# A change to a kernel

A Trainium2 kernel in raw Bass. Each change is traced through the code before it is run; then its result is given, and at the end why.

## The inputs

From the reference program:

~~~python
kernel_name = 'mk_adj_preln_d4_adj_r2_645b92'
~~~

The reference program's inputs, by name, type and shape:

~~~text
x: float32 [64, 128, 128]
adj: float32 [64, 128, 128]
L0_gnn_pool_p: float32 [128]
L0_gnn_W_ih: float32 [384, 128]
L0_gnn_W_hh: float32 [384, 128]
L0_gnn_b_ih: float32 [384]
L0_gnn_b_hh: float32 [384]
L0_gnn_W0: float32 [1, 128, 128]
L1_gnn_W_ioux: float32 [256, 128]
L1_gnn_b_ioux: float32 [256]
L1_gnn_W_iouh: float32 [256, 128]
L1_gnn_b_iouh: float32 [256]
L1_gnn_W_coux: float32 [128, 128]
L1_gnn_b_coux: float32 [128]
L1_gnn_W_couh: float32 [128, 128]
L1_gnn_b_couh: float32 [128]
L2_gnn_eps: float32 [1]
L2_gnn_W1: float32 [128, 256]
L2_gnn_b1: float32 [256]
L2_gnn_W2: float32 [256, 128]
L2_gnn_b2: float32 [128]
L3_gnn_W_rel: float32 [128, 128]
L3_gnn_b_rel: float32 [128]
L3_gnn_W_root: float32 [128, 128]
L3_gnn_ln_gamma: float32 [128]
L3_gnn_ln_beta: float32 [128]
~~~

## The kernel

This version passes the check below. Parts that the changes do not touch are left out, as marked.

~~~python
from contextlib import ExitStack
import concourse.bass as bass
from concourse import mybir
F32 = mybir.dt.float32
BF16 = mybir.dt.bfloat16
ALU = mybir.AluOpType
ACT = mybir.ActivationFunctionType
AX_X = mybir.AxisListType.X
P = 128
UN = 4
BLK = 8
GB = P // BLK
PRO = 24
RING = 2 * UN
SB = 4
LAG = 3
BAND = BLK + LAG - 1
LN_EPS = 1e-5
SMALLEST = 2.0 ** -126
def need(eng, sem, count):
    if isinstance(count, int) and count <= 0:
        return
# ... lines 23 to 43 stand in the diff
    if isinstance(t, int):
        return tile[:, t, :]
    return tile[:, bass.ds(t, 1), :].rearrange("p a d -> p (a d)")
def rows(tensor, t):
    if isinstance(t, int):
        return tensor[t, :, :]
    return tensor[bass.ds(t, 1), :, :].rearrange("a n m -> n (a m)")
def graph_layers(nc, d, out):
    x, adj = d["x"], d["adj"]
    T, N, D = x.shape
    NBLK = N // BLK
    NG = T // GB
# ... lines 56 to 60 left out
    with ExitStack() as ctx:
        def sb(name, shape):
            return ctx.enter_context(nc.sbuf_tensor(name, shape, F32))
        def sem(name):
            return ctx.enter_context(nc.semaphore(name))
        banks = [ctx.enter_context(nc.psum_tensor(f"bank{i}", [P, 512], F32)) for i in range(8)]
        ident = sb("ident", [P, P])
        below = sb("below", [P, P])
# ... lines 69 to 71 left out
        early = sb("early", [P, 13 * P + UN * 2 * P])
        w_nat = early[:, 0:13 * P].rearrange("p (i k) -> p i k", k=P)
        w_t = sb("w_t", [P, 13, P])
# ... lines 75 to 91 left out
        far_cols = NG * NG * NG * SB * BLK
        bdiag = sb("bdiag", [P, (SB + 1) * SB // 2 * T * BLK + 3 * far_cols])
        RUN = [(SB - e) * BLK for e in range(SB)]
        bd_near, o = [], 0
        for run in RUN:
            bd_near.append(bdiag[:, o:o + T * run].rearrange("p (g b i) -> p g b i", g=NG, b=GB))
            o += T * run
        bd_far = bdiag[:, o:o + 3 * far_cols].rearrange("p (c g b i) -> p c g b i", c=3, g=GB, b=SB)
# ... lines 100 to 106 left out
        st_a = sb("st_a", [P, UN, 6])
        mv_a = sb("mv_a", [P, UN, 2])
        rs_a = sb("rs_a", [P, UN, 3])
# ... lines 110 to 113 left out
        xa_s = early[:, 13 * P:13 * P + UN * 2 * P].rearrange("p (u n) -> p u n", u=UN)
        w_s = sb("w_s", [P, 2, P])
        r_s = sb("r_s", [P, P])
        z_s = sb("z_s", [P, P])
# ... lines 118 to 120 left out
        zw_s = sb("zw_s", [P, P])
        omz_s = sb("omz_s", [P, P])
        m_s = sb("m_s", [P, P])
        wn_s = sb("wn_s", [P, 2, P])
        st_b = sb("st_b", [P, UN, 6])
        mv_b = sb("mv_b", [P, UN, 2])
        rs_b = sb("rs_b", [P, UN, 3])
        h_b = sb("h_b", [P, UN, D])
        s_const = sem("const_ready")
        s_wload, s_wload3 = sem("weights_loaded"), sem("stage3_weights_loaded")
        s_xload = [sem("x_head_loaded"), sem("x_rest_loaded")]
        s_wt_ps = sem("w_turned")
# ... lines 133 to 139 stand in the diff
        at_ps, at_sb = sem("at_turned"), sem("at_copied")
        stA, mvA, rsA0, rsA = sem("stats_a"), sem("mean_var_a"), sem("var_eps_a"), sem("rstd_a")
        nmA, hA = sem("mean_rstd_a"), sem("h_a_ready")
        sc_done, th_done = sem("score_ready"), sem("tanh_score_ready")
        dv = sem("row_sum_steps")
        sb_ps = sem("score_dinv_spread")
        rk, pick_done = sem("rank_steps"), sem("pick_ready")
        adjn_done = sem("adjn_ready")
        xa_ps, xa_sb = sem("xa_product"), sem("xa_copied")
        r_ps, z_ps, n_ps = sem("r_gate_sum"), sem("z_gate_sum"), sem("n_gate_sum")
        r_done, z_done, n_done = sem("r_ready"), sem("z_ready"), sem("n_ready")
        hn_done, pre_done, zo_done, m_done, w_ready, omz_done = (sem("hn_scaled"), sem("n_input_ready"), sem("zw_ready"),
                                                       sem("omz_n_ready"), sem("w_ready"), sem("omz_ready"))
        wt_ps, wn_sb = sem("w_new_turned"), sem("w_new_copied")
        out_ps, x1_done = sem("layer0_product"), sem("x1_ready")
        mask_done = sem("adjn_masked")
        cleared = sem("block_diagonals_cleared")
        stB, mvB, rsB0, rsB = sem("stats_b"), sem("mean_var_b"), sem("var_eps_b"), sem("rstd_b")
        nmB, hB = sem("mean_rstd_b"), sem("h_b_ready")
        ht_ps, ht_sb = sem("h_b_turned"), sem("h_t_ready")
        bR, bZ, bN, bAT, bSB, bXA, bW, bO = banks
# ... lines 161 to 168 stand in the diff
        rx = sb("rx", [P, T])
        terms = sb("terms", [P, 5, T])
        omz, zx, c_omz, c_zx, xp_a = (terms[:, i, :] for i in range(5))
        fresh = sb("fresh", [P, 2, T])
        t1, p1 = fresh[:, 0, :], fresh[:, 1, :]
        wide = sb("wide", [P, 2 * BLK + 1, T])
        p2, p2_far = wide[:, 0:BLK + 1, :], wide[:, BLK + 1:2 * BLK + 1, :]
        h8 = slots1[:, :, :, :]
        cnt_of = [BLK - 1 - k + (BLK if k >= BLK - LAG else 0) for k in range(BLK)]
        cf_first = [sum(cnt_of[:k]) for k in range(BLK + 1)]
        def cf(k, i):
            o = (cf_first[k] + i) * T
            return first[:, o:o + T]
        coef = early[0:T, 0:N * BAND]
        CHUNKS = N * BAND // P
        cf_turned = wide[:, 0:CHUNKS, :]
        def h32(s):
            tile = early[:, 0:GB * P] if s == 0 else xpb[:, (s - 1) * SB * BLK:s * SB * BLK, :].rearrange("p n b -> p (n b)")
# ... lines 187 to 189 left out
        def mults(n):
            return sum(1 for i in range(n + 1) if wide_rows(i) > 0)
# ... lines 192 to 201 left out
        s_near = [sem(f"near_adj{e}") for e in range(2)]
        s_far = [sem("far_adj"), sem("far_adj_last")]
        s_tp, s_ta = sem("states_turned"), sem("states_copied")
# ... lines 205 to 208 left out
        acc_banks, bank_tr, job_banks = (bAT, bSB), bXA, (bW, bO)
        JOBS = ((4, 1, 1, (0,), 1, 0), (4, 2, 1, (0,), 1, 1), (4, 3, 1, (0,), 1, 2), (4, 4, 1, (0,), 1, 3),
# ... lines 211 to 215 left out
        def even_rows(count):
            return ((0, count),) if count % GB == 0 else ((0, count // GB * GB), (count // GB * GB, count))
        def far_width(window):
            return min(SB * BLK, N - (SB * window + 1) * BLK)
        def near_last(e):
            return min(SB * (e // SB) + SB, NBLK - 1)
        def group_nodes(e):
            return max(0, e * BLK - LAG), min(N, (e + 1) * BLK - LAG)
        def far_nodes(s):
            return max(0, s * SB * BLK - LAG), (s + 1) * SB * BLK - LAG
# ... lines 226 to 258 left out
        X_LOADS = (T - PRO) // UN
# ... lines 260 to 262 left out
        def _(sp):
            sp.dma_start(x_res[:, 0:PRO, :], x[0:PRO, :, :].rearrange("t n d -> n t d")).then_inc(s_xload[0], 16)
# ... lines 265 to 268 left out
            for i, name in ((W_IH, "L0_gnn_W_ih"), (W_HH, "L0_gnn_W_hh"), (W_IX, "L1_gnn_W_ioux"),
# ... lines 270 to 281 left out
            def load_rest(t, q, u, w):
                if isinstance(t, int) and PRO + t * UN < T:
                    some = slice(PRO + t * UN, PRO + (t + 1) * UN)
                    sp.dma_start(x_res[:, some, :], x[some, :, :].rearrange("t n d -> n t d")).then_inc(s_xload[1], 16)
                if isinstance(t, int) and t == PRO - 1:
# ... lines 287 to 294 left out
                    sp.dma_start(dst, src).then_inc(s_wload3, 16)
            def load_adj(t, q, u, w):
                need(sp, at_ps, t - UN + 1)
                need(sp, adjn_done, t - UN + 1)
                src = rows(adj, t)
                sp.dma_start(adj_s[:, u, :], src).then_inc(adj_in[u], 16)
            def store_at(t, q, u, w):
                need(sp, at_sb, t + 1)
                dst = rows(at_scr, t)
                sp.dma_start(dst, pa_s[:, u, 1, :]).then_inc(at_out[u], 16)
            def store_adjn(t, q, u, w):
# ... lines 306 to 312 stand in the diff
            sp.wait_ge(s_wt_sb, 5)
            sp.dma_start(coef[:, 0:(N - 1) * BAND].rearrange("b (n i) -> b n i", i=BAND), band).then_inc(s_cts, 16)
            def load_near(e):
                if e % SB == 0 and e > 0:
                    sp.wait_ge(s_acc, e)
                n0, n1 = group_nodes(e)
                run = (near_last(e) - e) * BLK
                for b in range(GB):
                    src = bass.AP(an_scr.tensor, b * NG * N * N + n0 * N + (e + 1) * BLK,
                                  [[N, n1 - n0], [N * N, NG], [1, run]])
                    sp.dma_start(bd_near[e % SB][b:(n1 - n0) * GB:GB, :, b, 0:run], src).then_inc(s_near[e % 2], 16)
# ... lines 324 to 328 left out
            def store_states(e, count):
                n0, n1 = group_nodes(e)
                sp.wait_ge(s_ta, count)
                sp.dma_start(h_scr[n0:n1, :, :].rearrange("k (b g) d -> (k b) (g d)", g=NG),
                             h8[0:(n1 - n0) * GB, e % SB, :, :].rearrange("p g d -> p (g d)")).then_inc(s_hscr, 16)
# ... lines 334 to 344 left out
            for m in range(NBLK):
                if 0 < m < NBLK - 1:
                    load_near(m)
                for k in range(BLK):
                    n = m * BLK + k
                    if m < NBLK - 1:
# ... lines 351 to 353 left out
                    if k == BLK - LAG:
                        store_states(m, m + 1)
                        if m in (SB - 1, 2 * SB - 1, 3 * SB - 1):
                            s = m // SB
                            n0, n1 = far_nodes(s)
                            sp.wait_ge(s_hscr, 16 * (m + 1))
                            sp.wait_ge(s_zx, s * SB * BLK)
                            sp.wait_ge(out_ps, T)
                            for p0, p1 in even_rows((n1 - n0) * SB):
                                src = bass.AP(h_scr.tensor, n0 * T * D + p0 * GB * D, [[GB * D, p1 - p0], [1, GB * D]])
                                sp.dma_start(h32(s)[p0:p1, :, :].rearrange("p g d -> p (g d)"), src).then_inc(s_h32, 16)
            store_states(NBLK, NBLK + 1)
# ... lines 366 to 369 left out
            def load_x(t, q, u, w):
                need(sp, q_x2, t - UN + 1)
                sp.dma_start(h_in[:, u, :], h_scr[:, t, :] if isinstance(t, int) else
# ... lines 373 to 381 left out
            sp.wait_ge(s_hscr, 16 * (NBLK + 1))
            sp.wait_ge(s_job_read, len(JOBS))
            sp.wait_ge(s_acc, NBLK - 1)
            pipeline(sp, T, [(0, load_x), (0, load_ae), (14, load_ac), (18, store_out)])
# ... lines 386 to 388 left out
        def _(pool):
# ... lines 390 to 392 left out
            g.memset(ident[:, :], 0.0).then_inc(s_const, 1)
            g.memset(below[:, :], -SMALLEST).then_inc(s_const, 1)
            pool.wait_ge(s_const, 4)
            g.affine_select(out=ident[:, :], in_=ident[:, :], compare_op=ALU.not_equal, fill=1.0, base=0,
                            pattern=[[-1, P]], channel_multiplier=1).then_inc(s_const, 1)
            g.affine_select(out=below[:, :], in_=below[:, :], compare_op=ALU.is_gt, fill=0.0, base=0,
# ... lines 399 to 404 left out
            def rstd(mv, ve_sem, mv_sem, out_sem, rs, read=None):
                def step(t, q, u, w):
                    if u % 2 == 0:
                        return
                    if read is not None:
                        need(pool, read, t - UN + 1)
                    two = slice(u - 1, u + 1)
                    need(pool, mv_sem, t + 1)
                    g.tensor_tensor(rs[:, two, 0:1], mv[:, two, 1:2], epsc[:, 0:2].rearrange("p (a b) -> p a b", b=1),
                                    ALU.add).then_inc(ve_sem, 1)
                    need(pool, ve_sem, pairs(q, u))
                    g.tensor_tensor(rs[:, two, 1:2], rs[:, two, 0:1], mhalf[:, 0:2].rearrange("p (a b) -> p a b", b=1),
                                    ALU.pow).then_inc(out_sem, 1)
                return step
# ... lines 419 to 439 stand in the diff
                for b in range(SB):
                    for r0, r1 in even_rows(n1 - n0):
                        src = bass.AP(an_scr.tensor, b * GB * N * N + (n0 + r0) * N + (SB * window + 1) * BLK,
                                      [[N, r1 - r0], [N * N, GB], [1, width]])
                        g.dma_start(bd_far[b + r0 * SB:r1 * SB:SB, slot, :, b, 0:width], src).then_inc(done, 16)
            pool.wait_ge(cleared, 2)
            for u in range(UN):
                pool.wait_ge(s_anout[u], 16 * (T // UN))
            pool.wait_ge(s_cf[BLK - 1], 16)
            load_far(0, 1, s_far[0])
            load_far(0, 2, s_far[0])
            load_far(1, 2, s_far[0])
            pool.wait_ge(s_job_read, 4)
            load_far(0, 3, s_far[0])
            pool.wait_ge(s_job_read, 8)
            load_far(1, 3, s_far[0])
            pool.wait_ge(s_job_read, 12)
            load_far(2, 3, s_far[1])
            pool.wait_ge(s_setp, 5)
            def adj_eps(t, q, u, w):
                need(pool, q_agp, t - UN + 1)
                need(pool, in_ld[u], 32 * (q + 1))
# ... lines 462 to 469 stand in the diff
            pipeline(pool, T, [(1, adj_eps), (1, x2b), (1, r3(0)), (11, r3(2)), (8, r3(1))])
        @block.scalar
        def _(act):
            a = nc.scalar
            a.preload_act_table_set("sigmoid_and_others")
            for c in range(4):
                n = min(4, 13 - 4 * c)
                act.wait_ge(s_wt_ps, c + 1)
                a.activation(w_t[:, 4 * c:4 * c + n, :], banks[c][:, 0:n * P], ACT.Copy).then_inc(s_wt_sb, 1)
            a.activation(bcol[:, :], banks[3][:, P:P + 16], ACT.Copy).then_inc(s_wt_sb, 1)
            act.wait_ge(s_wt_sb, 5)
            a.activation(w_s[:, 0, :], w_t[:, W_0, :], ACT.Copy).then_inc(w_ready, 1)
            act.wait_ge(s_setp, 3)
            act.wait_ge(s_rpn, 1)
            def sig_r(t, q, u, w):
                need(act, r_ps, t + 1)
                need(act, hn_done, t)
                a.activation(r_s[:, :], bR[:, 0:P], ACT.Sigmoid, bias=bias[:, 0:1]).then_inc(r_done, 1)
            def sig_z(t, q, u, w):
                need(act, z_ps, t + 1)
                need(act, zo_done, t)
                a.activation(z_s[:, :], bZ[:, 0:P], ACT.Sigmoid,
                             bias=bias[:, 1:2]).then_inc(z_done, 1)
            def tanh_n(t, q, u, w):
                need(act, pre_done, t + 1)
                need(act, m_done, t)
                a.activation(n_s[:, :], pre_s[:, :], ACT.Tanh, bias=bcol[:, 2:3]).then_inc(n_done, 1)
            def copy_at(t, q, u, w):
# ... lines 498 to 501 left out
            def relu_a(t, q, u, w):
                need(act, xa_ps, t - UN + 1)
                need(act, nmA, q * 2 + u // 2 + 1)
                a.activation(h_a[:, u, :], at(x_res, t), ACT.Relu, bias=rs_a[:, u, 2:3],
                             scale=rs_a[:, u, 1:2]).then_inc(hA, 1)
            def tanh_score(t, q, u, w):
# ... lines 508 to 510 left out
            def copy_xa(t, q, u, w):
                need(act, out_ps, t - UN + 1)
                need(act, xa_ps, t + 1)
                a.activation(xa_s[:, u, :], bXA[:, 0:2 * P], ACT.Copy).then_inc(xa_sb, 1)
            def copy_wn(t, q, u, w):
# ... lines 516 to 518 left out
            def relu_b(t, q, u, w):
                need(act, ht_ps, t - UN + 1)
                need(act, nmB, q * 2 + u // 2 + 1)
                a.activation(h_b[:, u, :], at(x_res, t), ACT.Relu, bias=rs_b[:, u, 2:3],
                             scale=rs_b[:, u, 1:2]).then_inc(hB, 1)
            def copy_ht(t, q, u, w):
                need(act, wt_ps, min(t + 6, T) if isinstance(t, int) else t + 6)
                need(act, ht_ps, t + 1)
                if isinstance(t, int):
                    dst = xh[:, :, :, t:t + 1]
                else:
                    alone(act)
# ... lines 531 to 538 stand in the diff
                act.wait_ge(s_r2p, n + 1)
                a.activation(rg[:, :], bR[:, col:col + T], ACT.Sigmoid, bias=bias[:, 2:3]).then_inc(s_r2, 1)
                need(act, s_zx, n)
                act.wait_ge(s_z2p, n + 1)
                a.activation(zg[:, :], bZ[:, col:col + T], ACT.Sigmoid,
                             bias=bias[:, 3:4]).then_inc(s_z2, 1)
                need(act, s_t1, n)
                a.activation(omz, bZ[:, col:col + T], ACT.Sigmoid, scale=-1.0,
                             bias=bias[:, 5:6]).then_inc(s_omz, 1)
            def copy_states(e):
                n0, n1 = group_nodes(e)
                need(act, s_hscr, 16 * (e - SB + 1))
                need(act, s_acc, SB * (e // SB) if e < NBLK else 0)
                act.wait_ge(s_tp, e + 1)
                a.activation(h8[0:(n1 - n0) * GB, e % SB, :, :], bank_tr[0:(n1 - n0) * GB, :].rearrange(
                    "p (g d) -> p g d", d=P), ACT.Copy).then_inc(s_ta, 1)
            for n in range(N):
# ... lines 556 to 558 left out
                a.activation(hc[:, :], bN[:, k * T:(k + 1) * T], ACT.Tanh, bias=bias[:, 4:5]).then_inc(s_hc, 1)
                if k == BLK - LAG:
                    copy_states(m)
            copy_states(NBLK)
# ... lines 563 to 567 left out
            def copy_agg(t, q, u, w):
                need(act, q_hip, (t - UN + 1) // 2 if isinstance(t, int) else 2 * q + (u // 2) - 1)
# ... lines 570 to 599 left out
            pipeline(act, T, [(5, hidden), (4, copy_agg), (15, copy_y1), (14, turn_g), (3, relu2), (10, relu3),
                              (13, norm_h3)])
        @block.vector
        def _(dve):
# ... lines 604 to 607 left out
                                   op1=ALU.mult, accum_out=pn2[:, :]).then_inc(s_setp, 1)
            dve.wait_ge(s_wt_sb, 5)
            v.tensor_tensor(bias[:, 0:2], bcol[:, 0:2], bcol[:, 3:5], ALU.add)
            v.tensor_tensor(bias[:, 2:4], bcol[:, 6:8], bcol[:, 8:10], ALU.add)
            v.tensor_tensor(bias[:, 4:5], bcol[:, 10:11], bcol[:, 11:12], ALU.add).then_inc(s_setp, 1)
            dve.wait_ge(s_setp, 2)
            v.tensor_scalar(bias[:, 5:6], bias[:, 3:4], -1.0, None, ALU.mult).then_inc(s_setp, 1)
            dve.wait_ge(s_const, 7)
            def spread_of(src, st, st_sem):
                def step(t, q, u, w):
                    v.bn_stats(st[:, u, :], src(t, u)).then_inc(st_sem, 1)
                return step
# ... lines 620 to 627 stand in the diff
            def mean_rstd(mv, rs, rs_sem, h_sem, out_sem):
                def step(t, q, u, w):
                    if u % 2 == 0:
                        return
                    two = slice(u - 1, u + 1)
                    need(dve, h_sem, t - UN + 1)
                    need(dve, rs_sem, pairs(q, u))
                    v.scalar_tensor_tensor(out=rs[:, two, 2:3], in0=mv[:, two, 0:1], scalar=-1.0, in1=rs[:, two, 1:2],
                                           op0=ALU.mult, op1=ALU.mult).then_inc(out_sem, 1)
                return step
            def score_a(t, q, u, w):
                need(dve, hA, t + 1)
                v.scalar_tensor_tensor(out=junk[:, 0, :], in0=h_a[:, u, :], scalar=1.0, in1=p_bc[:, :], op0=ALU.mult,
                                       op1=ALU.mult, accum_out=score[:, u, :]).then_inc(sc_done, 1)
            def stats_a(t, q, u, w):
                if isinstance(t, int):
                    dve.wait_ge(s_xload[t >= PRO], 16 if t < PRO else 16 * X_LOADS)
                elif not xload[0]:
                    dve.wait_ge(s_xload[1], 16 * X_LOADS)
                spread_of(lambda t, u: at(x_res, t), st_a, stA)(t, q, u, w)
            def row_sum(t, q, u, w):
# ... lines 649 to 652 left out
                v.tensor_reduce(dsum[:, u - 1:u + 1, 0:1], adj_s[:, u - 1:u + 1, :], AX_X, ALU.add).then_inc(dv, 1)
            def no_zero(t, q, u, w):
# ... lines 655 to 658 left out
                v.scalar_tensor_tensor(out=d[:, :, 1:2], in0=d[:, :, 0:1], scalar=0.0, in1=d[:, :, 0:1],
                                       op0=ALU.is_equal, op1=ALU.add).then_inc(dv, 1)
            def inverse(t, q, u, w):
# ... lines 662 to 666 left out
            def zero_kept(t, q, u, w):
# ... lines 668 to 674 left out
            def rank(t, q, u, w):
                need(dve, sb_ps, t + 1)
                v.scalar_tensor_tensor(out=junk[:, 1, :], in0=bSB[:, 0:P], scalar=score[:, u, :], in1=below[:, :],
                                       op0=ALU.subtract, op1=ALU.is_gt, accum_out=cnt[:, u, :]).then_inc(rk, 1)
            def scale_adj(t, q, u, w):
# ... lines 680 to 682 left out
            def rank3(t, q, u, w):
# ... lines 684 to 688 left out
            def gate_n(t, q, u, w):
                need(dve, n_ps, t + 1)
                need(dve, r_done, t + 1)
                v.scalar_tensor_tensor(out=hn_s[:, :], in0=bN[:, P:2 * P],
                                       scalar=bcol[:, 5:6], in1=r_s[:, :],
                                       op0=ALU.add, op1=ALU.mult).then_inc(hn_done, 1)
            def gate_n2(t, q, u, w):
                need(dve, hn_done, t + 1)
                v.tensor_tensor(pre_s[:, :], hn_s[:, :], bN[:, 0:P],
                                ALU.add).then_inc(pre_done, 1)
            def new_w(t, q, u, w):
                need(dve, omz_done, t + 1)
                need(dve, n_done, t + 1)
                v.tensor_tensor(m_s[:, :], omz_s[:, :], n_s[:, :], ALU.mult).then_inc(m_done, 1)
            def new_w2(t, q, u, w):
                need(dve, zo_done, t + 1)
                need(dve, wt_ps, t - 1)
                need(dve, m_done, t + 1)
                v.tensor_tensor(w_s[:, (u + 1) % 2, :], m_s[:, :], zw_s[:, :], ALU.add).then_inc(w_ready, 1)
            def x1(t, q, u, w):
                need(dve, out_ps, t + 1)
# ... lines 710 to 723 stand in the diff
                s_cts, 1)
            adds, added = [0], [0]
            def add_rows(to, rows_, done, count):
                n1 = to + rows_.shape[1]
                need(dve, done, count[0])
                v.tensor_tensor(xpb[:, to:n1, :], xpb[:, to:n1, :], rows_, ALU.add).then_inc(done, 1)
                count[0] += 1
            def add_wide(n):
                dve.wait_ge(s_p2, mults(n))
                if n % BLK in (0, 1, BLK - 1):
                    need(dve, s_acc_read, added[0])
# ... lines 735 to 742 left out
            for n in range(N):
# ... lines 744 to 754 left out
                if n < N - 1:
# ... lines 756 to 763 left out
                    v.tensor_tensor(xp_a, xpb[:, n + 1, :], c_zx, ALU.add).then_inc(s_xa, 1)
# ... lines 765 to 770 left out
                    v.tensor_tensor(state_and_next(n), terms[:, 1:5:3, :], fresh[:, :, :], ALU.add).then_inc(s_h, 1)
                else:
# ... lines 773 to 777 left out
                    v.tensor_tensor(h_t[:, n, :], t1, zx, ALU.add).then_inc(s_h, 1)
# ... lines 779 to 790 left out
                for item, (m0, k0, parts, sources, window, quarter) in enumerate(JOBS):
                    if (m0, k0 + parts - 1) == (m, k):
                        first_node, width = (SB * window + 1) * BLK, far_width(window)
                        dst = xpb[:, first_node:first_node + width, quarter:T:SB]
                        dve.wait_ge(s_job, item + 1)
                        need(dve, s_job_read, item)
                        v.tensor_tensor(dst, dst, job_banks[item % 2][:, 0:width * GB].rearrange("p (n b) -> p n b", b=GB),
                                        ALU.add).then_inc(s_job_read, 1)
            dve.wait_ge(s_wload3, 16 * NW3)
            v.tensor_scalar(eps1[:, :], eps1[:, :], 1.0, None, ALU.add).then_inc(s_setp, 1)
            dve.wait_ge(s_setp, 4)
            v.tensor_scalar(eye_eps[:, :], ident[:, :], eps1[:, 0:1], None, ALU.mult).then_inc(s_setp, 1)
            def x2(t, q, u, w):
# ... lines 804 to 806 left out
                v.tensor_tensor(x2_s[:, u, :], at(x_res, t), h_in[:, u, :], ALU.add).then_inc(q_x2, 1)
            def x3(t, q, u, w):
# ... lines 809 to 812 left out
                v.tensor_tensor(x3_s[:, u, :], at(x_res, t), (banks[2], banks[6])[u % 2][:, 0:P],
                                ALU.add).then_inc(q_x3, 1)
            def spread3(i, src, ready):
                def step(t, q, u, w):
                    need(dve, ready, t + 1)
                    v.bn_stats(st3[:, i, u, :], src[:, u, :]).then_inc(q_st[i], 1)
                return step
            def aggregate3(i):
                return aggregate(st3[:, i, :, :], mv3[:, i, :, :], q_st[i], q_mv[i])
            def finish_a(t, q, u, w):
                need(dve, q_cvp, t + 1)
                v.tensor_tensor(cb_s[:, u, :], banks[4 + u % 2][:, P:2 * P], brel_bc[:, :], ALU.add).then_inc(q_cb, 1)
            def finish_b(t, q, u, w):
# ... lines 826 to 828 left out
                v.scalar_tensor_tensor(out=o_s[:, u, :], in0=cb_s[:, u, :], scalar=0.0, in1=at(x_res, t),
                                       op0=ALU.max, op1=ALU.add).then_inc(q_o, 1)
            def x3h(t, q, u, w):
                need(dve, q_h3, t + 1)
                v.tensor_tensor(at(x_res, t), x3_s[:, u, :], h3_s[:, u, :], ALU.add).then_inc(q_x3h, 1)
            def nm3(i, h_sem):
                return mean_rstd(mv3[:, i, :, :], rs3[:, i, :, :], q_rs[i], h_sem, q_nm[i])
            pipeline(dve, T, [(1, x2), (8, x3), (11, x3h), (1, spread3(0, x2_s, q_x2)), (2, nm3(0, q_h2)), (9, nm3(1, q_h3)),
# ... lines 837 to 840 left out
        def _(pe):
            mm, turn = nc.tensor.matmul, nc.tensor.transpose
            pe.wait_ge(s_wload, 16 * NW)
            pe.wait_ge(s_const, 7)
            for i in range(13):
                ins = turn(banks[i // 4][:, (i % 4) * P:(i % 4 + 1) * P], w_nat[:, i, :], ident[:, :])
                if i % 4 == 3:
                    ins.then_inc(s_wt_ps, 1)
            turn(banks[3][:, P:P + 16], b_nat[:, :], ident[0:16, 0:16]).then_inc(s_wt_ps, 1)
            pe.wait_ge(s_wt_sb, 5)
            def add(out_, l, r, start=False):
                return mm(out_, l, r, start=start, stop=True, skip_group_check=True)
            def turn_adj(t, q, u, w):
                need(pe, at_sb, t)
                need(pe, adj_in[u], 16 * (q + 1))
                turn(bAT[:, 0:P], adj_s[:, u, :], ident[:, :]).then_inc(at_ps, 1)
            def spread(t, q, u, w):
                need(pe, adjn_done, t)
                need(pe, sc_done, t + 1)
                need(pe, dv, 4 * pairs(q, u))
                turn(bSB[:, 0:P], score[:, u, :].to_broadcast([P, P]), ident[:, :])
                turn(bSB[:, P:2 * P], dsum[:, u, 3:4].to_broadcast([P, P]), ident[:, :]).then_inc(sb_ps, 1)
            def pick_rows(t, q, u, w):
                need(pe, xa_sb, t)
                need(pe, hA, t + 1)
                need(pe, at_sb, t + 1)
# ... lines 867 to 877 stand in the diff
                add(bN[:, P:2 * P], w_t[:, W_HH + 2, :], w_s[:, u % 2, :]).then_inc(n_ps, 1)
                add(bZ[:, 0:P], w_t[:, W_HH + 1, :], w_s[:, u % 2, :]).then_inc(z_ps, 1)
            def turn_w(t, q, u, w):
                need(pe, wn_sb, t)
                need(pe, ht_sb, t - 5)
                need(pe, w_ready, t + 2)
                turn(bW[:, 0:P], w_s[:, (u + 1) % 2, :], ident[:, :]).then_inc(wt_ps, 1)
            def layer0(t, q, u, w):
                need(pe, x1_done, t)
                need(pe, wn_sb, t + 1)
                mm(bO[:, 0:P], xa_s[:, u, P:2 * P], wn_s[:, u % 2, :], start=True, stop=True).then_inc(out_ps, 1)
            def turn_h(t, q, u, w):
                need(pe, ht_sb, t)
                need(pe, wn_sb, min(t + 5, T) if isinstance(t, int) else t + 5)
                need(pe, hB, t + 1)
                need(pe, mask_done, t + 1)
                turn(bW[:, P:2 * P], h_b[:, u, :], ident[:, :])
                mm(bW[:, 2 * P:3 * P], h_b[:, u, :], ring(w), start=True, stop=True).then_inc(ht_ps, 1)
            def coef_turns(t, q, u, w):
                if isinstance(t, int) and t == T - 1:
                    pe.wait_ge(s_cts, 16)
                    pe.wait_ge(adjn_done, T)
                    pe.wait_ge(at_sb, T)
                    pe.wait_ge(pick_done, T)
                    for c in range(CHUNKS):
# ... lines 903 to 910 stand in the diff
                    j == 0)
            def turn_group(e):
                n0, n1 = group_nodes(e)
                pe.wait_ge(s_h, n1)
                need(pe, s_ta, e)
                for gg in range(NG):
                    ins = turn(bank_tr[0:(n1 - n0) * GB, gg * P:(gg + 1) * P], states[:, n0 * T + gg:n1 * T:NG],
                               ident[:, :])
                ins.then_inc(s_tp, 1)
            def near(e, target, groups):
                n0, n1 = group_nodes(e)
                kk = (n1 - n0) * GB
                cols = slice((target - e - 1) * BLK, (target - e) * BLK)
                for gg in groups:
                    opens = e == (target - 1) // SB * SB and gg == 0
                    if opens:
                        need(pe, s_acc_read, 3 * (target - 2))
                    if opens and target < 3:
                        pe.wait_ge(s_cts, 17)
# ... lines 930 to 946 stand in the diff
                            if 2 in sources:
                                pe.wait_ge(s_far[1], 16 * SB)
                            pe.wait_ge(s_h32, 16 * (max(sources) + 2))
                        for s, i in products[part * len(products) // parts:(part + 1) * len(products) // parts]:
                            n0, n1 = far_nodes(s)
                            kk = (n1 - n0) * SB
                            ins = add(job_banks[item % 2][:, 0:width * GB].rearrange(
                                "p (n b i) -> p i b n", b=SB, i=SB)[:, i, :, :], h32(s)[0:kk, quarter + SB * i, :],
                                bd_far[0:kk, FAR_SLOT[s, window], quarter + SB * i, :, 0:width],
# ... lines 956 to 961 stand in the diff
            pe.wait_ge(pre_done, T)
            own(bR, W_IX, 0, 0)
            own(bZ, W_IX + 1, 0, 0)
            add(bR[:, 0:T], w_t[:, W_IH1, :], xpb[:, 0, :]).then_inc(s_r2p, 1)
            add(bZ[:, 0:T], w_t[:, W_IH1 + 1, :], xpb[:, 0, :]).then_inc(s_z2p, 1)
# ... lines 967 to 1000 stand in the diff
                if k in (1, 3, 5, 7):
                    pe.wait_ge(s_omz, n + 1)
                    own(bZ, W_IX + 1, *((m, k // 2 + 1) if k < BLK - 1 else (m + 1, 0)))
                pe.wait_ge(s_xa, nxt)
                add(r_col, w_t[:, W_IH1, :], xp_a)
                pe.wait_ge(s_p1, nxt)
                add(r_col, w_t[:, W_IH1, :], p1).then_inc(s_r2p, 1)
                pe.wait_ge(s_h, nxt)
                add(z_col, w_t[:, W_IH1 + 1, :], xpb[:, nxt, :]).then_inc(s_z2p, 1)
            turn_group(NBLK)
            pe.wait_ge(s_ta, NBLK + 1)
            pe.wait_ge(s_hc, N)
            pe.wait_ge(s_wload3, 16 * NW3)
            def aggregate(t, q, u, w):
                need(pe, q_ags, t - 1)
                need(pe, q_h2, t + 1)
                need(pe, q_ae, t + 1)
                mm((banks[0], banks[7])[u % 2][:, 0:P], h2_s[:, u, :], ae_s[:, u, :], start=True,
                   stop=True).then_inc(q_agp, 1)
            def mlp_in(t, q, u, w):
# ... lines 1021 to 1025 left out
                mm(banks[1][:, 0:2 * P], w1[:, 0, :], two, start=True, stop=True)
                mm(banks[1][:, 2 * P:4 * P], w1[:, 1, :], two, start=True, stop=True).then_inc(q_hip, 1)
            def mlp_out(t, q, u, w):
                need(pe, q_x3, t - 1)
                need(pe, q_his, 4 * q + 2 * (u // 2) + 2)
                bank = (banks[2], banks[6])[u % 2]
                col = slice((u % 2) * P, (u % 2 + 1) * P)
                mm(bank[:, 0:P], hid_s[:, u // 2, 0, col], w2[:, 0, :], start=True, stop=False)
                mm(bank[:, 0:P], hid_s[:, u // 2, 1, col], w2[:, 1, :], start=False, stop=True).then_inc(q_w2p, 1)
            def turn_n3(t, q, u, w):
                need(pe, q_g3, t)
                need(pe, q_n3, t + 1)
                turn(banks[3][:, 0:P], n3_s[:, u, :], ident[:, :]).then_inc(q_n3p, 1)
            def rel_root(t, q, u, w):
                need(pe, q_cb, t - 1)
                need(pe, q_g3, t + 1)
                add(banks[4 + u % 2][:, 0:2 * P], g3_s[:, u, :], wrr[:, :, :].rearrange("p c n -> p (c n)"),
                    True).then_inc(q_y1p, 1)
            def conv(t, q, u, w):
                need(pe, q_y1, t + 1)
                need(pe, ac_ld[u], 16 * (q + 1))
                add(banks[4 + u % 2][:, P:2 * P], ac_in[:, u, :], y1_s[:, u, :]).then_inc(q_cvp, 1)
            pipeline(pe, T, [(5, mlp_in), (8, mlp_out), (4, aggregate), (15, rel_root), (14, turn_n3), (16, conv)])
# ... lines 1049 to 1067 left out
~~~

## The check

Each version is built for the chip and then run in the instruction-level simulator with its race detector on. The run must end, and the outputs must be finite and agree with the reference within bounds. A version can fail by a data race, a semaphore race, a deadlock, NaN or inf, wrong values, a read of memory that it has not written, or a refusal by the build. The simulator fills memory that was never written with NaN and refuses most reads of bytes that still belong to an earlier tile.

## Change 1, to the kernel above

~~~diff
--- before.py
+++ after.py
@@ -23,21 +23,11 @@
     eng.wait_ge(sem, count)
 def pipeline(eng, total, steps):
     last = max(lag for lag, _ in steps)
-    def one(s, su, q):
+    for s in range(total + last):
         for lag, step in steps:
-            if q is None:
-                t = s - lag
-                if 0 <= t < total:
-                    step(t, t // UN, t % UN, t % RING)
-            else:
-                step(q * UN + (su - lag), q + (su - lag) // UN, (su - lag) % UN, (su - lag) % RING)
-    for s in range(PRO):
-        one(s, 0, None)
-    with eng.Fori(PRO // UN // 2, total // UN // 2) as trip:
-        for su in range(2 * UN):
-            one(None, su, trip * 2)
-    for s in range(total, total + last):
-        one(s, 0, None)
+            t = s - lag
+            if 0 <= t < total:
+                step(t, t // UN, t % UN, t % RING)
 def pairs(q, u):
     return q * 2 + u // 2 + 1
 def at(tile, t):
@@ -133,7 +123,6 @@
         s_wt_sb = sem("w_turned_copied")
         s_setp = sem("setup_vector_step")
         s_rpn = sem("pool_norm_ready")
-        s_alone = sem("lone_wait")
         adj_in = [sem(f"adj_in{i}") for i in range(UN)]
         at_out = [sem(f"at_out{i}") for i in range(UN)]
         s_anout = [sem(f"adjn_stored{i}") for i in range(UN)]
@@ -161,8 +150,6 @@
         def ring(w):
             return slots1[:, w % UN, 2 + w // UN, :]
         W_IH, W_HH, W_0, W_IX, W_IH1, W_CX, W_CH = 0, 3, 6, 7, 9, 11, 12
-        def alone(eng):
-            eng.sem_inc(s_alone, 1)
         rg = sb("rg", [P, T])
         zg = sb("zg", [P, T])
         hc = sb("hc", [P, T])
@@ -306,7 +293,7 @@
                 need(sp, adjn_done, t + 1)
                 dst = rows(an_scr, t)
                 sp.dma_start(dst, an_s[:, u, :]).then_inc(s_anout[u], 16)
-            pipeline(sp, T, [(0, load_adj), (0, load_rest), (4, store_at), (6, store_adjn)])
+            pipeline(sp, T, [(6, store_at), (2, load_adj), (0, load_rest), (6, store_adjn)])
             for u in range(UN):
                 sp.wait_ge(s_anout[u], 16 * (T // UN))
             band = bass.AP(an_scr.tensor, 1, [[N * N, T], [N + 1, N - 1], [1, BAND]])
@@ -419,21 +406,17 @@
             def mask_adj(t, q, u, w):
                 need(pool, ht_ps, t - RING + 1)
                 need(pool, adjn_done, t + 1)
-                if not isinstance(t, int):
-                    alone(pool)
                 g.affine_select(out=ring(w), in_=an_s[:, u, :], compare_op=ALU.is_ge, fill=0.0, base=0,
                                 pattern=[[-1, P]], channel_multiplier=1).then_inc(mask_done, 1)
             def one_minus_z(t, q, u, w):
                 need(pool, m_done, t)
                 need(pool, z_done, t + 1)
-                if not isinstance(t, int):
-                    alone(pool)
                 g.tensor_scalar(omz_s[:, :], z_s[:, :], -1.0, 1.0, ALU.mult, ALU.add).then_inc(omz_done, 1)
             def gate_z(t, q, u, w):
                 need(pool, w_ready, t + 1)
                 g.tensor_tensor(zw_s[:, :], z_s[:, :], w_s[:, u % 2, :], ALU.mult).then_inc(zo_done, 1)
-            pipeline(pool, T, [(8, one_minus_z), (8, gate_z), (2, rstd(mv_a, rsA0, mvA, rsA, rs_a)),
-                               (11, rstd(mv_b, rsB0, mvB, rsB, rs_b, hB)), (7, mask_adj)])
+            pipeline(pool, T, [(8, gate_z), (8, one_minus_z), (11, rstd(mv_b, rsB0, mvB, rsB, rs_b, hB)), (8, mask_adj),
+                               (1, rstd(mv_a, rsA0, mvA, rsA, rs_a, hA))])
             def load_far(s, window, done):
                 n0, n1 = far_nodes(s)
                 slot, width = FAR_SLOT[s, window], far_width(window)
@@ -462,8 +445,6 @@
                 g.tensor_tensor(ae_s[:, u, :], ae_in[:, u, :], eye_eps[:, :], ALU.add).then_inc(q_ae, 1)
             def x2b(t, q, u, w):
                 need(pool, q_x2, t + 1)
-                if not isinstance(t, int):
-                    alone(pool)
                 g.tensor_tensor(at(x_res, t), x2_s[:, u, :], b2_bc[:, :], ALU.add).then_inc(q_x2b, 1)
             def r3(i):
                 return rstd(mv3[:, i, :, :], q_ve[i], q_mv[i], q_rs[i], rs3[:, i, :, :])
@@ -531,8 +512,8 @@
                     dst = xh[:, :, :, bass.ds(t, 1)]
                 a.activation(dst, bW[:, P:3 * P].rearrange("p (c n a) -> p c n a", c=2, a=1),
                              ACT.Copy).then_inc(ht_sb, 1)
-            pipeline(act, T, [(8, sig_r), (8, sig_z), (5, tanh_score), (8, tanh_n), (3, copy_at), (6, copy_xa),
-                              (9, copy_wn), (4, relu_a), (13, relu_b), (14, copy_ht)])
+            pipeline(act, T, [(8, sig_r), (4, copy_at), (8, sig_z), (5, tanh_score), (13, relu_b), (8, tanh_n), (9, copy_wn),
+                              (4, relu_a), (6, copy_xa), (14, copy_ht)])
             def gates(n):
                 col = n % BLK * T
                 need(act, s_rx, n)
@@ -620,8 +601,6 @@
             def aggregate(st, mv, st_sem, mv_sem):
                 def step(t, q, u, w):
                     need(dve, st_sem, t + 1)
-                    if not isinstance(t, int):
-                        alone(dve)
                     v.bn_aggr(mv[:, u, :], st[:, u, :]).then_inc(mv_sem, 1)
                 return step
             xload = [False]
@@ -710,14 +689,11 @@
                 v.tensor_tensor(at(x_res, t), at(x_res, t), bO[:, 0:P], ALU.add).then_inc(x1_done, 1)
             def stats_b(t, q, u, w):
                 need(dve, x1_done, t + 1)
-                if not isinstance(t, int):
-                    alone(dve)
                 spread_of(lambda t, u: at(x_res, t), st_b, stB)(t, q, u, w)
-            pipeline(dve, T, [(8, gate_n), (8, gate_n2), (5, rank), (2, aggregate(st_a, mv_a, stA, mvA)),
-                              (12, mean_rstd(mv_b, rs_b, rsB, hB, nmB)), (8, new_w),
-                              (3, mean_rstd(mv_a, rs_a, rsA, hA, nmA)), (8, new_w2), (3, row_sum),
-                              (5, scale_adj), (10, x1), (3, no_zero), (5, rank3), (1, stats_a), (3, inverse),
-                              (10, stats_b), (4, score_a), (3, zero_kept), (10, aggregate(st_b, mv_b, stB, mvB))])
+            pipeline(dve, T, [(8, gate_n), (0, stats_a), (8, gate_n2), (5, rank), (5, scale_adj), (10, x1), (8, new_w), (3, no_zero),
+                              (0, aggregate(st_a, mv_a, stA, mvA)), (2, mean_rstd(mv_a, rs_a, rsA, hA, nmA)), (8, new_w2),
+                              (3, inverse), (10, stats_b), (4, score_a), (2, row_sum), (3, zero_kept),
+                              (11, mean_rstd(mv_b, rs_b, rsB, hB, nmB)), (10, aggregate(st_b, mv_b, stB, mvB)), (5, rank3)])
             dve.wait_ge(s_ctp, 1)
             v.tensor_copy(cf_turned[:, 0:8, :], bAT[:, :].rearrange("p (c b) -> p c b", b=T))
             v.tensor_copy(cf_turned[:, 8:CHUNKS, :], bSB[:, 0:(CHUNKS - 8) * T].rearrange("p (c b) -> p c b", b=T)).then_inc(
@@ -867,11 +843,12 @@
                 need(pe, pick_done, t + 1)
                 mm(bXA[:, 0:2 * P], h_a[:, u, :], pa_s[:, u, :, :].rearrange("p c n -> p (c n)"),
                    start=True, stop=True).then_inc(xa_ps, 1)
-            def gru_in(t, q, u, w):
-                need(pe, xa_sb, t + 1)
-                for bank, done, w in ((bR, r_done, W_IH), (bZ, z_done, W_IH + 1), (bN, pre_done, W_IH + 2)):
+            def gru_in(bank, done, w_i):
+                def step(t, q, u, w):
+                    need(pe, xa_sb, t + 1)
                     need(pe, done, t)
-                    add(bank[:, 0:P], w_t[:, w, :], xa_s[:, u, 0:P], True)
+                    add(bank[:, 0:P], w_t[:, w_i, :], xa_s[:, u, 0:P], True)
+                return step
             def gru_state(t, q, u, w):
                 need(pe, w_ready, t + 1)
                 add(bR[:, 0:P], w_t[:, W_HH, :], w_s[:, u % 2, :]).then_inc(r_ps, 1)
@@ -903,8 +880,16 @@
                         bank = (bAT, bSB)[c // 8]
                         ins = turn(bank[:, c % 8 * T:(c % 8 + 1) * T], coef[:, c * P:(c + 1) * P], ident[0:T, 0:T])
                     ins.then_inc(s_ctp, 1)
-            pipeline(pe, T, [(8, gru_state), (10, layer0), (6, pick_rows), (5, spread), (14, turn_h), (9, turn_w),
-                             (3, turn_adj), (7, gru_in), (13, coef_turns)])
+            def unread(count):
+                for _ in range(count):
+                    mm(bank_tr[:, 0:P], ident[:, :], below[:, :], start=True, stop=True)
+            def drain(t, q, u, w):
+                if isinstance(t, int) and t >= T - 8:
+                    pe.wait_ge(xa_sb, T)
+                    unread(4 if t >= T - 6 else 2)
+            pipeline(pe, T, [(8, gru_state), (5, spread), (10, layer0), (3, turn_adj), (14, turn_h), (9, turn_w), (7, gru_in(bR, r_done, W_IH)),
+                             (6, pick_rows), (7, gru_in(bZ, z_done, W_IH + 1)), (7, gru_in(bN, pre_done, W_IH + 2)),
+                             (13, coef_turns), (14, drain)])
             def own(bank, w, m, j):
                 n0 = m * BLK + 2 * j
                 add(bank[:, 2 * j * T:(2 * j + 2) * T], w_t[:, w, :], h_t[:, n0:n0 + 2, :].rearrange("p n b -> p (n b)"),
@@ -930,17 +915,21 @@
                     ins = add(acc_banks[target % 2][:, :].rearrange("p (i b g) -> p g b i", g=NG, i=BLK)[:, gg, :, :],
                               h8[0:kk, e % SB, gg, :], bd_near[e % SB][0:kk, gg, :, cols], opens)
                 return ins
-            def busy_slots(m, k):
-                own_terms = 1 if k in (0, 2, 4, BLK - 1) else 0
-                near_terms = 3 if 1 <= k < BLK - LAG and 3 * (k - 1) < 4 * (m % SB) and m < NBLK - 1 else 0
-                far_terms = 2 if any(m == job[0] and job[1] <= k < job[1] + job[2] for job in JOBS) else 0
-                return own_terms + near_terms + far_terms
-            def far(m, k):
+            EARLY = (2, 2, 2, 2, 3, 1, 0, 0)
+            def near_early(m, k, gap):
+                todo = [(e, gg) for e in range(m - m % SB, m) for gg in range(NG)]
+                o, count = sum(EARLY[:k]), EARLY[k]
+                ahead = count // 2 if k < 4 else max(count - 1, 0)
+                todo = todo[o:o + ahead] if gap == 0 else todo[o + ahead:o + count]
+                for e, gg in todo if m < NBLK - 1 else ():
+                    near(e, m + 1, (gg,))
+                return len(todo)
+            def far(m, k, gap):
                 for item, (m0, k0, parts, sources, window, quarter) in enumerate(JOBS):
                     if m == m0 and k0 <= k < k0 + parts:
                         width = far_width(window)
                         products = [(s, i) for s in sources for i in range(SB)]
-                        part = k - k0
+                        parts, part = 2 * parts, 2 * (k - k0) + gap
                         if part == 0:
                             need(pe, s_job_read, item - 1)
                             pe.wait_ge(s_far[0], 16 * SB * (8 if window == 3 else 5))
@@ -956,6 +945,8 @@
                                 (s, i) == products[0])
                         if part == parts - 1:
                             ins.then_inc(s_job, 1)
+                        return 1
+                return 0
             pe.wait_ge(ht_sb, T)
             pe.wait_ge(x1_done, T)
             pe.wait_ge(z_done, T)
@@ -967,34 +958,39 @@
             for n in range(N):
                 m, k = n // BLK, n % BLK
                 goes_on = m < NBLK - 1
+                filled = near_early(m, k, 0) + far(m, k, 0)
                 if k < BLK // 2:
                     need(pe, s_hc, n)
                     own(bN, W_CX, m, k)
+                    filled += 1
                 if k == BLK - LAG:
                     turn_group(m)
-                if k == BLK - 2 and goes_on:
+                    filled += 2
+                if k == BLK - 2:
                     pe.wait_ge(s_ta, m + 1)
-                    pe.wait_ge(s_near[m % 2], 16 * GB * (m // 2 + 1))
-                    near(m, m + 1, (0, 1))
+                    if goes_on:
+                        pe.wait_ge(s_near[m % 2], 16 * GB * (m // 2 + 1))
+                        near(m, m + 1, (0, 1))
+                        filled += 2
+                unread(2 - filled)
                 pe.wait_ge(s_rx, n + 1)
                 add(bN[:, k * T:(k + 1) * T], w_t[:, W_CH, :], rx[:, :]).then_inc(s_c2p, 1)
                 if n == N - 1:
                     break
+                filled = near_early(m, k, 1) + far(m, k, 1)
                 if k == BLK - 1:
                     own(bR, W_IX, m + 1, 0)
+                    filled += 2
                 elif k in (0, 2, 4):
                     own(bR, W_IX, m, k // 2 + 1)
-                if 1 <= k < BLK - LAG and goes_on:
-                    early = [(e, gg) for e in range(m - m % SB, m) for gg in range(NG)]
-                    for e, gg in early[3 * (k - 1):3 * k]:
-                        near(e, m + 1, (gg,))
-                far(m, k)
+                    filled += 1
+                else:
+                    filled += 1
                 if k == BLK - 2 and goes_on:
                     near(m, m + 1, (2, 3)).then_inc(s_acc, 1)
-                if k not in (BLK - LAG, BLK - 2):
-                    need(pe, s_ta, m + (k == BLK - 1))
-                    for _ in range(2 - busy_slots(m, k)):
-                        mm(bank_tr[:, 0:P], ident[:, :], below[:, :], start=True, stop=True)
+                    filled += 2
+                if k != BLK - LAG:
+                    unread(2 - filled if n > 0 else 10)
                 nxt = n + 1
                 col = nxt % BLK * T
                 r_col, z_col = bR[:, col:col + T], bZ[:, col:col + T]
~~~

### Trace

1. The diff, in order.
   - `pipeline` is fully unrolled. `s_alone` and `alone(...)` go.
   - SP: `load_adj` lag 0 to 2, `store_at` lag 4 to 6.
   - Pool: `gate_z` is put before `one_minus_z`; `rstd` for a gets lag 1 and a read guard `hA`; `mask_adj` gets lag 8.
   - ACT: the pipeline list is reordered.
   - DVE: the list is reordered; `stats_a`, `row_sum`, both `mean_rstd` steps and the stage-a aggregate come one step sooner or more.
   - PE: `gru_in` is split over bR, bZ, bN; `unread` and `drain` write `bank_tr` (bXA).
   - PE, second layer: `near_early`, two-gap `far`, and fillers counted by `filled`.

2. Unrolling. With integer t every step takes its integer branch, and t runs 0 to T-1 for each lag. `need` drops counts at or below 0. One use of `alone(act)` remains in `copy_ht`, under `else:` of `isinstance(t, int)`. Is it reached with the name gone? Every t is now an int, so the name is never looked up. This closes.

3. SP. `load_adj(t)` at step t+2 waits for `at_ps` and `adjn_done` at t-3, that is `turn_adj(t-4)` on PE step t-1 and `scale_adj(t-4)` on DVE step t+1. `row_sum(t)` on DVE step t+2 needs that load. SP reaches it after `store_at(t-4)`, which needs `copy_at(t-4)` on ACT step t. No cycle appears.

4. DVE counter `dv`. For a pair ending at t=1, `row_sum` runs at step 3 and `no_zero`, `inverse`, `zero_kept` at step 4; the next `row_sum`, t=3, is at step 5. The four increments per pair keep their order, so `need(pe, dv, 4 * pairs(q, u))` keeps its meaning. `rank` still precedes `scale_adj`, so `adjn_done` still covers both reads of bSB. The bodies of `rank3` and `inverse` are left out.

5. ACT and stage b. `relu_b(t)` at step t+13 needs the `nmB` of its pair; for even t that is `mean_rstd` at t+1, DVE step t+12. It needs Pool's `rstd` on step t+12, whose statistics come from DVE step t+11. This holds.

6. Pool gates, quoted:
   `gate_z`: `need(pool, w_ready, t + 1)`, then `g.tensor_tensor(zw_s[:, :], z_s[:, :], w_s[:, u % 2, :], ALU.mult).then_inc(zo_done, 1)`.
   `one_minus_z`: `need(pool, m_done, t)`, `need(pool, z_done, t + 1)`, then the read of `z_s`.
   Only `one_minus_z` waits for `z_done`. The old list had `(8, one_minus_z), (8, gate_z)`, so `gate_z(t)` inherited `z_done >= t+1` from the instruction in front of it. The new list begins with `(8, gate_z), (8, one_minus_z)`. Does some other wait supply it?

7. Trip t=0, Pool step 8. `gate_z(0)` waits `w_ready >= 1`. That count comes from the ACT copy into `w_s[:, 0, :]` during setup, before any sigmoid. The Pool work ahead of it is the stage-a `rstd` up to t=5, whose guard is `hA` at 2 and whose inputs are stage-a statistics. None of these waits for `z_done`. ACT's `sig_z(0)` writes `z_s` at its step 8, after `z_ps >= 1`, which needs the first gate products, `xa_sb >= 1`, and so the whole pick chain. `gate_z(0)` can therefore read `z_s` before its first write, and nothing orders the two.

8. Middle trip t=20. `gate_z(20)` waits `w_ready >= 21`, raised by `new_w2(19)`. Pool's latest `z_done` wait is 20, from `one_minus_z(19)`. `sig_z(20)` waits `z_ps >= 21`, raised by `gru_state(20)`, which itself starts after `w_ready >= 21`. The same semaphore value thus releases both Pool's read and the chain PE to ACT that rewrites `z_s`. The last trip, t=T-1, has the same form. Could ACT's write be held back until the read is done? `sig_z(20)` waits `zo_done >= 20`, which is only `gate_z(19)`. Nothing orders the read with the write in either direction.

9. The opposite hazard: `sig_z(t+1)` waits `zo_done >= t+1`. Formerly that followed `one_minus_z(t)`'s read on Pool; now `zo_done` is raised before it. Is the read covered elsewhere? `z_ps` for t+1 needs `w_ready >= t+2`, from `new_w2(t)` after `m_done >= t+1`, from `new_w(t)` after `omz_done >= t+1`. That chain closes this direction. The fault stays the one of step 8. The Trainium skill states that the engines run independently and that only semaphores order them, so the positions of the steps in the lists give no order between Pool and ACT.

10. `gru_in` split: `need(pe, done, t)` stands before each start matmul, and each bank's state product follows on PE one step later. `bN`'s `pre_done` comes after `hn_done`. This closes.

11. `drain` at t = T-8 and later waits `xa_sb >= T`; the last `pick_rows` is at step T+5, `drain` starts at step T+6. bXA has no reader left. In the node loop, `turn_group` at k=5 sets `filled >= 2`, so no filler follows in that gap; gap 1 of k=5 is skipped; k=6 waits `s_ta >= m+1` first. The fillers are ordered with `copy_states`.

12. `near_early`: the counts sum to 12, the most that m%4=3 has. For m=1, k=0 gap 0 issues e=0 gg=0 with `opens`; `need(pe, s_acc_read, 3 * (target - 2))` is 0, and `h8` and `bd_near` of block 0 were waited at k=6 of block 0. `far` for job 0 splits four products 2 and 2, the start flag stays on `products[0]` and `s_job` follows the last. Later JOBS rows are left out.

13. Weighing. The second-layer changes hold where printed. The certain fault is `gate_z` reading `z_s` with no wait on `z_done`, from the first trip on. It would also bring NaN from unwritten bytes at t=0 and stale values later, but the unordered pair Pool read and ACT write exists on every schedule, and the race detector is on. The forecast is a data race on `z_s`.

Verdict before the run: it fails with a data race (chance of passing: 3 in 100).

### Result

The version read memory that it had not written, or went out of bounds.

~~~text
RuntimeError: Attempt to read data for sbuf tensor z_s (id: 41) accessed memory that's uninitialized
~~~

## Trying a fix

Steps 6 and 7 found it: the uninitialized `z_s` (id 41) is what `gate_z(0)` reads before `sig_z(0)` writes it. A repair must put `z_done >= t + 1` before that read; stating it inside `gate_z` keeps the new list order.

~~~diff
--- before.py
+++ after.py
@@ -415,4 +415,5 @@
             def gate_z(t, q, u, w):
                 need(pool, w_ready, t + 1)
+                need(pool, z_done, t + 1)
                 g.tensor_tensor(zw_s[:, :], z_s[:, :], w_s[:, u % 2, :], ALU.mult).then_inc(zo_done, 1)
             pipeline(pool, T, [(8, gate_z), (8, one_minus_z), (11, rstd(mv_b, rsB0, mvB, rsB, rs_b, hB)), (8, mask_adj),
~~~

`gate_z(t)` now starts after `sig_z(t)`, which needs only `zo_done >= t` from the earlier trip, so the wait closes no cycle. The next write of `z_s` follows `one_minus_z(t)` through `omz_done`, `m_done`, `w_ready` and `z_ps`. The `z_done` count only grows on ACT. The remaining risk is a second fault, in the moved stage-a steps or the second-layer fillers, that the early stop hid. Chance of passing: 85 in 100.

The patched version passed the check.

The run confirms that ordering `gate_z`'s read after `sig_z` cures the fault; the later trips' order was not tested alone, and the patched version was not run on a chip. The wait gives up only a start of `gate_z` before `z_s` is ready; the new list order stays. The forecast's "needs only `zo_done >= t`" is false: `sig_z` also has `need(act, z_ps, t + 1)`. That wait closes no cycle either.

## Why change 1 failed

The deciding rule comes from the code, and from the Trainium skill's overview that engines run in parallel and synchronize only through semaphores. Before the change, list order protected `gate_z`: `one_minus_z(t)` ran first on Pool and had already waited for `sig_z(t)`. A chip could be harmed too: nothing holds `gate_z(t)` back until `sig_z(t)` has written `z_s`, so old or leftover gate values could enter `zw_s` and then `w_s` (not run).

The trace in hindsight. Steps 6 to 8 found the real cause, and their counts hold on recount. The forecast kind of failure was wrong, and the error is in step 13. It ranked the unordered pair first because it "exists on every schedule", and took for granted that the race detector would report before the read itself was refused.

Step 7 already had what was needed: `gate_z(0)` "can therefore read `z_s` before its first write". It left the read as a possibility, without concluding which side comes first. Pool's earlier stage-a work waits for other engines at most for `hA >= 2`, raised by `relu_a(1)`, and for `mvA >= 6`, raised on DVE step 5 ahead of `rank3(0)`. ACT issues `copy_xa(0)` and `relu_a(3)` after `relu_a(1)` and before `sig_z(0)`, which also waits for the pick chain and the gate products. That comparison makes the unwritten read the likely first event, under a check that lists such a read as a failure.

Step 13 also spoke of NaN at t=0, but here the read was refused before any value moved on. The missing order for later trips in step 8 is real by the code, though no run shows it.

To carry over. When two steps on one engine swap places, check whether the one now first relied on a semaphore wait inside the other. If it reads a buffer on trip 0, compare its remaining waits with the chain to the first write, since an unwritten read may be reported before the race.
